# A change to a kernel

A Trainium2 kernel in raw Bass. Each change is traced through the code before it is run; then its result is given, and at the end why.

## The inputs

The reference program's inputs, by name, type and shape:

~~~text
x: float32 [8, 256, 512]
ctx_2048: float32 [8, 256, 512]
L0_xattn_ssm_kernel: float32 [32, 512]
L0_xattn_D: float32 [32]
L0_ffn_gate_w: float32 [16, 512]
L0_ffn_w_gate: float32 [16, 512, 352]
L0_ffn_w_up: float32 [16, 512, 352]
L0_ffn_w_down: float32 [16, 352, 512]
L0_ffn_sw_gate: float32 [512, 704]
L0_ffn_sw_up: float32 [512, 704]
L0_ffn_sw_down: float32 [704, 512]
~~~

## The kernel

This version passes the check below. Parts that the changes do not touch are left out, as marked.

~~~python
import concourse.bass as bass
from concourse import mybir
from contextlib import ExitStack
fp32 = mybir.dt.float32
fp32r = mybir.dt.float32r
bf16 = mybir.dt.bfloat16
int32 = mybir.dt.int32
ALU = mybir.AluOpType
ACT = mybir.ActivationFunctionType
AX = mybir.AxisListType
P = 128
PASSES = ((0, 0), (0, 1), (1, 0))
def wait(eng, sem, value):
    if not (isinstance(value, int) and value <= 0):
        eng.wait_ge(sem, value)
def xattn_moe_kernel(nc, x, ctx, taps, skip, gate_w, w_gate, w_up, w_down, sw_gate, sw_up, sw_down, out):
    B, ROWS, L = x.shape
    H = taps.shape[0]
    HD = ROWS // H
    E, _, I = w_gate.shape
# ... lines 21 to 23 left out
    LB = L // P
    GH = 4
# ... lines 26 to 28 left out
    TT = GR // TR
    GT = TT * P
    PAIRS = HD * (HD + 1) // 2
    PW = PAIRS * B
    POFF = [B * sum(HD - d for d in range(s)) for s in range(HD + 1)]
# ... lines 34 to 39 stand in the diff
    REST = SK[-1]
    UP = IS + E
    EJ = -(-I // P)
    EK = [min(P, I - j * P) for j in range(EJ)]
    HALVES = CAP // P
    NT = NG * TT
    TE = NT * E
# ... lines 47 to 53 stand in the diff
    xn_g = xn_dram.rearrange("(b g t r) l -> g t r b l", b=B, t=TT, r=TR)
    out_g = out.rearrange("b (g t r) l -> g t r b l", t=TT, r=TR)
    out_rows = out.rearrange("b r l -> (b r) l")
# ... lines 57 to 59 left out
    with es:
        def sem(name):
            return es.enter_context(nc.semaphore(name))
# ... lines 63 to 86 left out
        carrier_d = place("carrier_d", [P, 2], fp32)
# ... lines 88 to 92 left out
        xstat = place("xstat", [P, TT, 6], fp32)
        xmv = place("xmv", [P, TT, 2], fp32)
        xve = place("xve", [P, TT], fp32)
        xrs = place("xrs", [P, TT], fp32)
        xnm = place("xnm", [P, TT], fp32)
# ... lines 98 to 130 left out
        kv = place("kv", [P, 2, KB, PW], fp32)
        kv_more = []
        kvh_at = cursor[0]
        kvh = place("kvh", [P, 2, KB, PW], fp32r)
        kvl = place("kvl", [P, 2, KB, PW], fp32r)
        kvl_end = cursor[0]
        for n in range(2):
            cursor[0] = kvh_at + (2 * n + 1) * KB * PW * 4
            kv_more.append(place(f"kv_more{n}", [P, LB, PW], fp32))
        assert cursor[0] <= kvl_end
        cursor[0] = kvl_end
        toep, tlast, tstep = [], [], []
        for n in range(2):
            toep_at = cursor[0]
            toep.append(place(f"toep{n}", [P, 2, L], fp32r))
# ... lines 146 to 148 left out
        zs = place("zs", [P, PW], fp32)
# ... lines 150 to 155 left out
        pad = place("pad", [H, TW], fp32)
        skip_t = place("skip_t", [H, 1], fp32)
        steps_of = place("steps_of", [H, 2, 2 * P], fp32)
        assert cursor[0] <= prod_end
        cursor[0] = xT_at
        padhl = place("padhl", [H, 2, TW], fp32r)
# ... lines 162 to 165 left out
        stephl = place("stephl", [H, 2, 2, 2 * P], fp32r)
# ... lines 167 to 215 left out
        mb = es.enter_context(nc.psum_tensor("mb", [P, 2, 512], fp32))
        weighed = [yo, xn]
# ... lines 218 to 226 stand in the diff
        ctx_in, x_in = sem("ctx_in"), sem("x_in")
        toep_in = [sem("toep_in0"), sem("toep_in1")]
# ... lines 229 to 235 left out
        steps_hl, steps_out = sem("steps_hl"), sem("steps_out")
# ... lines 237 to 241 left out
        x_stat, x_rs, x_nrm = sem("x_stat"), sem("x_rs"), sem("x_nrm")
# ... lines 243 to 245 left out
        kv_m, kv_l = sem("kv_m"), sem("kv_l")
        kv_h = sem("kv_h")
        conv = sem("conv")
# ... lines 249 to 282 left out
        def raw_shared(piece):
            if piece == 2:
# ... lines 285 to 294 stand in the diff
        BY_HALVES = (0, 1, 2, GH, GH + 1)
        FIRST_POOL = 3
        def gu_bank(g, i):
            if isinstance(g, int) and g == NG - 1 and i in (2, 3):
                return yb[:, 2 * i - 3, :]
            return gu[:, i % 2, :]
        def by_halves(n):
            return isinstance(n, int) and n in BY_HALVES
        FIRST_HOMES = {1: ((gu, 0), (yb, 0)), 2: ((yb, 2), (gu, 0)), GH: ((gu, 0), (yb, 0)),
                       GH + 1: ((yb, 2), (yb, 0))}
        def home(n, half):
            return FIRST_HOMES.get(n, ((yb, 0), (yb, 2)))[half] if isinstance(n, int) else ((yb, 0), (yb, 2))[half]
# ... lines 307 to 313 left out
        def _(sp):
            def load_group(g, parts="cx"):
                for t in range(TT):
                    if "c" in parts:
                        sp.dma_start(c_t[:, t, :], c_g[g, t]).then_inc(ctx_in, 16)
                for t in range(TT):
                    if "x" in parts:
                        landed = x_more if isinstance(g, int) and g == 1 else x_in
                        sp.dma_start(x_t[:, bass.ds(g % 3, 1), t, :].rearrange("p s l -> p (s l)"),
                                     x_g[g, t]).then_inc(landed, 16)
            def load_toep(n, k):
                h = toep_dram[n]
                if plain(n):
                    src = bass.AP(h.tensor, h.offset, [[1, P], [TW, 2], [1, L]])
                    sp.dma_start(toep[k][:].bitcast(fp32), src).then_inc(toep_in[k], 16)
                else:
                    src = bass.AP(h.tensor, h.offset + P, [[1, P], [TW, 2], [1, L - P]])
                    sp.dma_start(tlast[k][:].bitcast(fp32), src).then_inc(toep_in[k], 16)
                    h = step_dram[n]
                    src = bass.AP(h.tensor, h.offset, [[1, P], [2 * P, 4], [1, P]])
                    sp.dma_start(tstep[k][:].rearrange("p h d c -> p (h d) c").bitcast(fp32), src)\
                        .then_inc(toep_in[k], 16)
# ... lines 336 to 342 stand in the diff
                    sp.dma_start(raw_shared(piece)[:, 0:IS], sw_gate[rows, :]).then_inc(swraw_in[piece], 16)
                    sp.dma_start(raw_shared(piece)[:, IS:2 * IS], sw_up[rows, :]).then_inc(swraw_in[piece], 16)
# ... lines 345 to 352 left out
            def store(dst_g, src, g, done, signal, count):
                for t in range(TT):
                    wait(sp, done, count + t + 1)
                    sp.dma_start(dst_g[g, t], src[:, t, :]).then_inc(signal, 16)
            def steps(g, heads, post, chunk, ahead):
                for hl in range(GH):
                    if heads:
                        n = GH * g + hl
                        if not (isinstance(n, int) and n + 2 >= H):
                            sp.wait_ge(conv, n + 1)
                            load_toep(n + 2, hl % 2)
                    if hl == 0 and post:
                        store(xn_g, xn, g - 1, t_nrm, xn_out, TT * (g - 1))
                    if hl == 0 and chunk:
                        store(out_g, yo, g - 2, dn_ok, out_out, TT * (g - 2))
                    if hl == 1 and ahead:
                        wait(sp, x1_ok, TT * g)
                        wait(sp, c_tr, TT * (g + 2))
# ... lines 371 to 380 stand in the diff
            sp.wait_ge(c_tr, TT)
            load_group(1, parts="c")
            load_shared(0)
            load_first(2)
            load_first(3)
            load_shared(1)
# ... lines 387 to 401 stand in the diff
            low_done(sp, 2)
            load_shared(LB + 1)
            sp.wait_ge(conv, 5)
            load_toep(6, 0)
            store(xn_g, xn, 0, t_nrm, xn_out, 0)
            sp.wait_ge(conv, 6)
            load_toep(7, 1)
            sp.wait_ge(x1_ok, TT)
            sp.wait_ge(c_tr, TT * 3)
            load_group(3)
            sp.wait_ge(conv, 7)
            load_toep(8, 0)
            low_done(sp, LB)
            load_shared(LB + 2)
            sp.wait_ge(conv, 8)
            load_toep(9, 1)
# ... lines 418 to 431 left out
            sp.wait_ge(conv, H)
# ... lines 433 to 457 left out
        def _(pe):
            def transposes(dst, src):
                for c in range(LB):
                    last = pe.transpose(dst[:, c * P:(c + 1) * P], src(c), ident[:])
                return last
            def free(n, half):
                if isinstance(n, int) and n < GH + 2:
# ... lines 465 to 474 left out
                elif half == 0:
                    wait(pe, d_mul, n)
            def joined(n, s):
# ... lines 478 to 481 left out
                def terms(lb, parts):
                    for i, (m, taps_of) in enumerate(parts):
                        for a, b in PASSES:
                            last = pe.matmul(yb[:, lb, 0:PW], taps_of(a), (kvh, kvl)[b][:, s, m, :],
                                             start=(i == 0 and (a, b) == PASSES[0]),
                                             stop=(i == len(parts) - 1 and (a, b) == PASSES[-1]))
                    return last
                terms(3, ((LB, block(2)),)).then_inc(z_mm, 1)
                terms(0, ((0, block(0)),))
                terms(1, ((0, block(1)), (1, block(0))))
# ... lines 492 to 498 stand in the diff
                        pe.wait_ge(kv0_m, 2)
                    else:
# ... lines 501 to 513 stand in the diff
                for lb in range(LB):
# ... lines 515 to 531 stand in the diff
                    for i, (m, a, b) in enumerate(steps):
                        d = (LB - 1 - lb + m) * P
                        rhs = (kvh, kvl)[b]
                        last = pe.matmul(bank[:, at, 0:PW], toep[s][:, a, d:d + P], rhs[:, s, m, :],
                                         start=(i == 0), stop=(i == len(steps) - 1))
                last.then_inc(conv, 1)
# ... lines 538 to 543 left out
            def prep_q(g):
                wait(pe, lg_ok, g - 1)
                for t in range(TT):
                    pe.wait_ge(x_nrm, TT * g + t + 1)
                    pe.wait_ge(k_ev, TT * g + t + 1)
                    transposes(mb[:, t, :], lambda c: xq[:, t, (LB - 1 - c) * P:(LB - c) * P]).then_inc(q_tr, 1)
            def mixed_out(g, nq, tiles=range(TT)):
                for t in tiles:
                    wait(pe, q_ev, TT * nq + t + 1)
                    pe.wait_ge(d_sum, GH * g + (t + 1) * GH // TT)
                    last = transposes(mb[:, t, :], lambda c: oT[:, LB - 1 - c, t * P:(t + 1) * P])
                    last.then_inc(o_tr, 1)
# ... lines 556 to 560 left out
            def router_waits(g):
                pe.wait_ge(lgT_ok, g + 1)
                pe.wait_ge(n_l, TT * g + TT)
                if not isinstance(g, int) or g < NG - 1:
                    pe.wait_ge(k_ev, TT * g + TT * 2)
            def router(g):
                at = SK[-1]
                for t in range(TT):
                    last = pe.transpose(mb[:, 1, t * E:(t + 1) * E], lgT[at:at + E, t * P:(t + 1) * P],
                                        ident[at:at + E, at:at + E])
                last.then_inc(lg_tr, 1)
            def gate_up(g, i, parts=range(2)):
                j = ORDER[i]
                bank = gu_bank(g, i)
                if isinstance(g, int) and g == 0 and i == 0:
# ... lines 576 to 582 left out
                elif isinstance(g, int) and g == NG - 1:
# ... lines 584 to 592 left out
                for u in parts:
                    m = SK[j] + (E if j == SJ - 1 and u == 0 else 0)
                    for c in range(LB):
                        for a, b in PASSES:
                            col = u * UP + j * P
                            last = pe.matmul(bank[0:m, u * GT:(u + 1) * GT], sw[:, c, a, col:col + m],
                                             xT[:, c, b, :], start=(c == 0 and (a, b) == PASSES[0]),
                                             stop=(c == LB - 1 and (a, b) == PASSES[-1]))
                if 1 in parts:
                    last.then_inc(gu_mm, 1)
            def down(g, tiles=range(TT), chunks=range(-1, SJ - 1)):
                last_chunk = isinstance(g, int) and g == NG - 1
                sums = mb if last_chunk else gu
                later_chunk = isinstance(g, int) and g == NG - 2
                if isinstance(g, int) and g == 0:
# ... lines 608 to 637 left out
            def steps(g, prep, post, chunk):
                if chunk:
                    convolve(GH * g, 0)
                    mixed_out(g - 1, g)
                    down(g - 2)
# ... lines 643 to 650 stand in the diff
                if post:
                    gate_up(g - 1, 0)
                    gate_up(g - 1, 1)
                convolve(GH * g + 2, 2)
# ... lines 655 to 659 left out
                if prep and chunk:
                    prep_q(g + 1)
                if not prep:
                    mixed_out(g, g, [0])
                convolve(GH * g + 3, 3)
                if post:
                    gate_up(g - 1, 4)
                if prep and not chunk:
                    prep_q(g + 1)
                if post:
                    gate_up(g - 1, 5)
            def idle_products(count):
                for _ in range(count):
                    pe.matmul(gu[:, 1, 0:P], ident[:], ident[:], start=True, stop=True)
# ... lines 674 to 681 stand in the diff
            pe.wait_ge(k_ev, 2 * TT)
            for c in range(LB):
                last = pe.transpose(mb[:, 0, c * E:(c + 1) * E], gate_rows[:, c * P:(c + 1) * P], ident[0:E, 0:E])
            last.then_inc(gate_t, 1)
            convolve(2, 2)
            convolve(3, 3)
            pe.wait_ge(gate_h, 1)
            pe.wait_ge(gate_l, 1)
            prep_q(1)
# ... lines 691 to 696 left out
            mixed_out(NG - 1, NG - 1, [1])
# ... lines 698 to 724 left out
            def rows_t(e, k):
                pe.wait_ge(rows_in[k], 16 * HALVES * ((e - k) // 2) + 16 * HALVES if isinstance(e, int)
                           else e * (8 * HALVES) + (16 - 8 * k) * HALVES)
                if isinstance(e, int) and e == 0:
# ... lines 729 to 733 left out
            def expert_gu(e, k, j):
# ... lines 735 to 740 left out
                if isinstance(e, int) and e == 0 and j == TT:
# ... lines 742 to 817 left out
        def _(act):
            def split_shared(piece):
                if piece < LB:
                    act.wait_ge(swraw_in[piece], 32)
                    raw = raw_shared(piece)
                    act.activation(sw[:, piece, 0, 0:IS], raw[:, 0:IS], ACT.Copy)
                    act.activation(sw[:, piece, 0, UP:UP + IS], raw[:, IS:2 * IS], ACT.Copy).then_inc(sw_h, 1)
                else:
                    act.wait_ge(sd_in[(piece - LB) % 2], 32 * ((piece - LB) // 2 + 1)
                                + (16 if piece == SW_PIECES - 1 else 0))
                    for h in range(2):
                        j = 2 * (piece - LB) + h
                        m = SK[j] if j < SJ - 1 else 2 * REST
                        last = act.activation(sd[0:m, j, 0, :], raw_down(piece)[0:m, h, :], ACT.Copy)
                    last.then_inc(sw_h, 1)
            def norm(dst, src, t, rs, nb, signal):
                act.activation(dst, src, ACT.Identity, bias=nb[:, t:t + 1], scale=rs[:, t:t + 1]).then_inc(signal, 1)
# ... lines 835 to 847 left out
            def evacuate(dst, g, arrived, signal, free, free_at):
                for t in range(TT):
# ... lines 850 to 852 left out
                    act.activation(tile, mb[:, t, :].rearrange("p (c w) -> p c w", c=LB), ACT.Copy).then_inc(signal, 1)
            def round_kv(n, s):
                act.wait_ge(kv_m, n)
                if isinstance(n, int) and n == GH + 1:
                    act.wait_ge(conv, n - 2)
                elif not whole(n - 2):
                    act.wait_ge(conv, n - 1)
                nb = LB if plain(n) else KB
                act.activation(kvh[:, s, 0:nb, :], kv[:, s, 0:nb, :], ACT.Copy).then_inc(kv_h, 1)
            def copy_z(n):
                if not plain(n):
                    act.wait_ge(z_mm, n - (PLAIN - 1))
                    act.activation(zs[:], yb[:, 3, 0:PW], ACT.Copy).then_inc(z_cp, 1)
            def keep_logits(g):
# ... lines 867 to 869 left out
                act.activation(lgT[m:m + E, :], gu[m:m + E, 0, 0:GT], ACT.Copy).then_inc(lgT_ok, 1)
            def silu(g, i):
# ... lines 872 to 875 left out
                if i == 0 and not (isinstance(g, int) and g == NG - 1):
                    keep_logits(g)
            def round_mid(g, i):
# ... lines 879 to 882 left out
                act.activation(midh[0:m, j, :], mid[0:m, i % 2, :], ACT.Copy).then_inc(mid_h, 1)
            def round_tokens(g):
                for t in range(TT):
                    act.wait_ge(n_tr, TT * g + t + 1)
                    wait(act, gu_mm, SJ * g)
                    act.activation(xT[:, :, 0, t * P:(t + 1) * P], mb[:, t, :].rearrange("p (c k) -> p c k", c=LB),
                                   ACT.Copy).then_inc(n_h, 1)
            def keep_scores(g):
                act.wait_ge(lg_tr, g + 1)
                act.activation(logits[:, bass.ds(g, 1), :].rearrange("p a e -> p (a e)"), mb[:, 1, 0:TT * E],
                               ACT.Copy).then_inc(lg_ok, 1)
# ... lines 894 to 900 left out
            def first_steps():
                split_shared(LB)
                norm_tokens(0)
                act.wait_ge(taps_out, 16)
                act.wait_ge(steps_out, 16)
                round_tokens(0)
                round_kv(GH + 2, 0)
# ... lines 908 to 911 left out
                round_kv(GH + 3, 1)
# ... lines 913 to 917 left out
                round_kv(GH + 4, 0)
# ... lines 919 to 922 left out
                round_kv(GH + 5, 1)
            def steps(g, prep):
                round_kv(GH * g + 2, 0)
# ... lines 926 to 930 left out
                round_kv(GH * g + 3, 1)
# ... lines 932 to 937 left out
                if prep:
                    round_kv(GH * g + 4, 0)
# ... lines 940 to 947 left out
                if prep:
                    round_kv(GH * g + 5, 1)
# ... lines 950 to 954 left out
            act.dma_start(tap_rows[:], taps).then_inc(taps_in, 16)
            act.dma_start(skip_t[:], skip.rearrange("(h a) -> h a", a=1)).then_inc(skip_in, 16)
# ... lines 957 to 965 stand in the diff
            evacuate(kT, 1, c_tr, k_ev, kv_m, 0)
            split_shared(0)
            act.wait_ge(gate_t, 1)
            act.activation(sw[:, :, 0, IS:UP], mb[:, 0, 0:LB * E].rearrange("p (c e) -> p c e", c=LB),
                           ACT.Copy).then_inc(gate_h, 1)
# ... lines 971 to 977 stand in the diff
            first_steps()
            steps(2, True)
# ... lines 980 to 992 left out
            act.activation(tot_b[:].rearrange("p (e n) -> p e n", n=NT),
                           run_b[:].rearrange("p (e n) -> p e n", n=NT)[:, :, NT - 1:NT].broadcast_to([P, E, NT]),
                           ACT.Copy).then_inc(rt_tot, 1)
            def split_w(e, k, c):
                act.wait_ge(raw_in[k], 32 * ((e - k) // 2) + 32 if isinstance(e, int) else e * 16 + (32 - 16 * k))
                wait(act, e_mm, EJ * e - EJ)
                act.activation(ew[k][:, c, 0, :], raw_w[k][:, c, :], ACT.Copy).then_inc(ew_h, 1)
            def split_d(e, k):
                act.wait_ge(rawd_in[k], 32 * ((e - k) // 2) + 32 if isinstance(e, int) else e * 16 + (32 - 16 * k))
                wait(act, e_dn, HALVES * e - HALVES)
                act.activation(ed[k][:, 0:2, 0, :], raw_d[k][:, 0:2, :], ACT.Copy)
                act.activation(ed[k][0:EK[2], 2, 0, :], raw_d[k][0:EK[2], 2, :], ACT.Copy).then_inc(ed_h, 1)
            def weigh(e, k):
                if isinstance(e, int) and e == 0:
# ... lines 1007 to 1009 left out
                for h in range(HALVES):
                    act.wait_ge(e_dn, HALVES * e + h + 1)
                    wait(act, added, 16 * HALVES * (e - 1))
                    act.activation(weighed[k][:, h, :], mb[:, h, :], ACT.Copy, scale=slot_wts[:, e, h:h + 1]).then_inc(e_ok, 1)
            def round_rows(e, k):
                for h in range(HALVES):
                    act.wait_ge(g_tr, HALVES * e + h + 1)
                    wait(act, e_mm, EJ * e - EJ)
                    act.activation(xgT[k][:, :, 0, h * P:(h + 1) * P],
                                   yb[:, h, :].rearrange("p (c n) -> p c n", c=LB), ACT.Copy).then_inc(g_h, 1)
# ... lines 1020 to 1024 left out
            def e_round(e, k, j):
# ... lines 1026 to 1028 left out
                act.activation(midh[0:m, EJ * k + j, :], mid[0:m, s, :], ACT.Copy).then_inc(e_midh, 1)
# ... lines 1030 to 1070 left out
        def _(pool):
# ... lines 1072 to 1080 left out
            pool.memset(pad[:], 0.0).then_inc(pad_ok, 1)
# ... lines 1082 to 1096 left out
            def inverse_x(g):
                inverse(xrs, xnb, xve, xnm, x_pow, x_stat, g + 1, x_nrm, x_rs)
            def inverse_t(g):
                inverse(trs, tnb, tve, tnm, t_pow, t_stat, g + 1, t_nrm, t_rs)
            def pairs(n, g, hl):
                s = hl % 2
# ... lines 1103 to 1111 stand in the diff
                    w = (HD - d) * B
                    last = pool.tensor_tensor(to[:, :, POFF[d]:POFF[d] + w], src[:, :, 0:w],
                                              src[:, :, d * B:HD * B], ALU.mult)
                if plain(n):
                    last.then_inc(kv_m, 1)
                else:
                    last.then_inc(kv_p, 1)
# ... lines 1119 to 1125 stand in the diff
                    pool.wait_ge(conv, n - 1)
                pool.wait_ge(kv_m, n)
                nb = LB if plain(n) else KB
                pool.tensor_tensor(kvl[:, s, 0:nb, :], kv[:, s, 0:nb, :], kvh[:, s, 0:nb, :].bitcast(fp32), ALU.subtract)\
                    .then_inc(kv_l, 1)
            def low_mid(g, i):
# ... lines 1132 to 1135 left out
                pool.tensor_tensor(midl[0:m, j, :], mid[0:m, i % 2, :], midh[0:m, j, :].bitcast(fp32), ALU.subtract)\
                    .then_inc(mid_l, 1)
            def low_rest(g):
                pool.wait_ge(mid_h, SJ * g + 1)
                pool.tensor_tensor(midh[REST:2 * REST, SJ - 1, :], mid[0:REST, 0, :],
                                   midh[0:REST, SJ - 1, :].bitcast(fp32), ALU.subtract).then_inc(rest_l, 1)
            def split_shared(piece):
                pool.wait_ge(sw_h, piece + 1)
                if piece == LB:
                    pool.tensor_tensor(sd[:, 0:2, 1, :], raw_down(piece), sd[:, 0:2, 0, :].bitcast(fp32),
                                       ALU.subtract).then_inc(sw_lp, 1)
                    return
                for to, at in ((0, 0), (UP, IS)):
                    last = pool.tensor_tensor(sw[:, piece, 1, to:to + IS], raw_shared(piece)[:, at:at + IS],
                                              sw[:, piece, 0, to:to + IS].bitcast(fp32), ALU.subtract)
                last.then_inc(sw_lp, 1)
            def first_steps():
                inverse_t(0)
                split_shared(3)
                pairs(GH + 2, 1, 2)
                low_kv(GH + 2, 0)
# ... lines 1157 to 1163 stand in the diff
                pairs(GH + 4, 2, 0)
                low_mid(0, 2)
                inverse_x(2)
                low_mid(0, 3)
                low_kv(GH + 4, 0)
# ... lines 1169 to 1171 left out
                low_kv(GH + 5, 1)
            def steps(g, prep, rest=True):
# ... lines 1174 to 1178 left out
                low_kv(GH * g + 2, 0)
                pairs(GH * g + 3, g, 3)
                low_kv(GH * g + 3, 1)
# ... lines 1182 to 1184 left out
                if prep:
                    inverse_x(g + 1)
                    low_kv(GH * g + 4, 0)
                    pairs(GH * g + 5, g + 1, 1)
                low_mid(g - 1, 2)
# ... lines 1190 to 1203 stand in the diff
                    inverse_x(0)
                w = (HD - d) * B
                last = pool.tensor_tensor(kv[:, 0, 0:LB, POFF[d]:POFF[d] + w], kT[:, 0, :, 0:w],
# ... lines 1207 to 1210 left out
            pairs(3, 0, 3)
            pairs(GH, 1, 0)
# ... lines 1213 to 1219 stand in the diff
            first_steps()
            steps(2, True, False)
# ... lines 1222 to 1227 left out
            parts = [0]
            def weights(i):
# ... lines 1230 to 1232 left out
                def step(ins):
                    parts[0] += 1
                    ins.then_inc(rt_step, 1)
                    pool.wait_ge(rt_step, parts[0])
# ... lines 1237 to 1240 left out
                step(pool.tensor_tensor(left, w, part(3), ALU.subtract))
                step(pool.tensor_copy(part(4), left))
                step(pool.tensor_tensor(w, left, part(4), ALU.subtract))
# ... lines 1244 to 1254 left out
            def scatter(e, k):
                wait(pool, added, 16 * HALVES * e)
                if isinstance(e, int) and e == 0:
# ... lines 1258 to 1272 left out
            pool.wait_ge(conv, H)
# ... lines 1274 to 1290 left out
        def _(dve):
            links = [0]
            def link(ins):
                links[0] += 1
                ins.then_inc(chain, 1)
                dve.wait_ge(chain, links[0])
            def split_shared(piece):
                dve.wait_ge(sw_h, piece + 1)
                if piece < LB:
                    for to, at in ((0, 0), (UP, IS)):
                        last = dve.tensor_tensor(sw[:, piece, 1, to:to + IS], raw_shared(piece)[:, at:at + IS],
                                                 sw[:, piece, 0, to:to + IS].bitcast(fp32), ALU.subtract)
                    last.then_inc(sw_l, 1)
                else:
                    for h in range(2):
                        j = 2 * (piece - LB) + h
                        m = SK[j] if j < SJ - 1 else 2 * REST
                        last = dve.tensor_tensor(sd[0:m, j, 1, :], raw_down(piece)[0:m, h, :],
                                                 sd[0:m, j, 0, :].bitcast(fp32), ALU.subtract)
                    last.then_inc(sw_l, 1)
            def stats(tile, st, mv, ve, nm, signal, tiles=range(TT)):
                for t in tiles:
                    dve.bn_stats(st[:, t, :], tile(t))
                if TT - 1 not in tiles:
                    return
                dve.drain()
                for t in range(TT):
                    dve.bn_aggr(mv[:, t, :], st[:, t, :])
                dve.drain()
                dve.tensor_scalar(nm[:], mv[:, :, 0:1].rearrange("p t a -> p (t a)"), -1.0, None, ALU.mult)
                dve.tensor_scalar(ve[:], mv[:, :, 1:2].rearrange("p t a -> p (t a)"), EPS, None, ALU.add)\
                    .then_inc(signal, 1)
            def x_tile(g, t):
# ... lines 1324 to 1344 stand in the diff
                else:
                    dve.wait_ge(conv, n + 1)
                dve.wait_ge(q_ev, TT * g + TT)
                wait(dve, d_sum, n)
                if not plain(n):
                    dve.wait_ge(z_ok, n - (PLAIN - 1))
                q = qT[:, bass.ds(g % 2, 1), :, hl * HD * B:(hl + 1) * HD * B].rearrange("p s c w -> p (s c) w")
                def blocks(lo, hi, bank=yb, at=0):
                    for d in range(HD):
                        w = (HD - d) * B
                        pair = bank[:, at:at + hi - lo, POFF[d]:POFF[d] + w].rearrange("p c (a u) -> p c a u", u=2)
                        first = q[:, lo:hi, 0:w].rearrange("p c (a u) -> p c a u", u=2)
                        second = q[:, lo:hi, d * B:HD * B].rearrange("p c (a u) -> p c a u", u=2)
                        last = dve.tensor_tensor(prod[:, lo:hi, d * B // 2:HD * B // 2, d, :], pair, first, ALU.mult)
                        if d:
                            last = dve.tensor_tensor(prod[:, lo:hi, 0:w // 2, HD - d, :], pair, second, ALU.mult)
                    return last
                if by_halves(n) and n == GH:
                    blocks(LB // 2, LB, *home(n, 1)).then_inc(d_half, 1)
# ... lines 1364 to 1369 stand in the diff
                    blocks(0, LB).then_inc(d_mul, 1)
            def add_up(n, g, hl):
                dve.wait_ge(d_mul, n + 1)
                wait(dve, o_tr, TT * g)
                dve.tensor_reduce(oT[:, :, hl * HD * B:(hl + 1) * HD * B].rearrange("p c (a u) -> p c a u", u=2),
                                  prod[:].rearrange("p c a i u -> p c a u i"), AX.X, ALU.add)\
                    .then_inc(d_sum, 1)
            def add_x(g, tiles=range(TT)):
                if isinstance(g, int) and g == 0:
                    low_done(dve, 2)
                if isinstance(g, int) and g == 1:
                    low_done(dve, LB + 1)
                for t in tiles:
                    dve.wait_ge(o_tr, TT * g + t + 1)
                    wait(dve, dn_ok, TT * (g - 1))
                    dve.tensor_tensor(x1_tile(g, t), mb[:, t, ::-1], x_tile(g, t), ALU.add).then_inc(x1_ok, 1)
                dve.wait_ge(x1_ok, TT * g + tiles[-1] + 1)
                wait(dve, t_rs, g)
                dve.tensor_copy(carrier_d[:, 0:1], carrier_d[:, 1:2])
                stats(lambda t: x1_tile(g, t), tstat, tmv, tve, tnm, t_stat, tiles)
            def low_tokens(g):
                for t in range(TT):
# ... lines 1392 to 1394 left out
                    dve.tensor_tensor(xT[:, :, 1, cols], mb[:, t, :].rearrange("p (c n) -> p c n", c=LB),
                                      xT[:, :, 0, cols].bitcast(fp32), ALU.subtract).then_inc(n_l, 1)
            def middle(g, i):
# ... lines 1398 to 1400 left out
                last_group = isinstance(g, int) and g == NG - 1
# ... lines 1402 to 1408 left out
            def low_rest(g):
                dve.wait_ge(mid_h, SJ * g + 1)
                wait(dve, dn_mm, TT * g)
                dve.tensor_tensor(midh[REST:2 * REST, SJ - 1, :], mid[0:REST, 0, :],
                                  midh[0:REST, SJ - 1, :].bitcast(fp32), ALU.subtract).then_inc(rest_l, 1)
            def low_mid(g, i):
# ... lines 1415 to 1417 left out
                dve.tensor_tensor(midl[:, j, :], mid[:, i % 2, :], midh[:, j, :].bitcast(fp32), ALU.subtract)\
                    .then_inc(last_l, 1)
            def chunk_sum(g, tiles=range(TT)):
                for t in tiles:
                    dve.wait_ge(dn_mm, TT * g + t + 1)
                    wait(dve, out_out, 16 * TT * g)
                    sums = mb if isinstance(g, int) and g == NG - 1 else gu
                    dve.tensor_tensor(yo[:, t, :], sums[:, t, :], x1_tile(g, t), ALU.add).then_inc(dn_ok, 1)
            def scores(i):
                tiles = ROUND[i]
                dve.wait_ge(lg_ok, tiles.stop // TT)
                src = logits[:].rearrange("p g (t e) -> p (g t) e", e=E)[:, tiles, :]
                link(dve.tensor_reduce(r_max[:, tiles], src, AX.X, ALU.max))
                dve.tensor_tensor(rep[:, tiles, 0:E], src,
                                  r_max[:, tiles].unsqueeze(2).broadcast_to([P, width(tiles), E]),
                                  ALU.subtract).then_inc(rt, 1)
# ... lines 1434 to 1440 left out
            def slot_columns():
# ... lines 1442 to 1444 left out
                link(dve.memset(col(2), 1.0))
                link(dve.memset(reset[:].rearrange("p (e n) -> p e n", n=NT)[:, :, 0:1], 0.0))
            def find(i):
# ... lines 1448 to 1451 left out
                link(last)
            def choose(i):
                tiles = ROUND[i]
                dve.tensor_reduce(r_sum[:, tiles], top8[:, tiles, 0:TOPK], AX.X, ALU.add)
                link(dve.memset(top8[:, tiles, TOPK:8], -1.0))
                for t in range(tiles.start, tiles.stop):
                    last = dve.match_replace(rep[:, t, :], top8[:, t, :], scp[:, t, :], -2.0)
                link(last)
                link(dve.tensor_tensor(by_tile(chosen_b, tiles), rep[:, tiles, 0:E], scp[:, tiles, 0:E],
                                       ALU.not_equal))
            def rates(i):
                tiles = ROUND[i]
                link(dve.tensor_reduce(r_all[:, tiles], scp[:, tiles, 0:E], AX.X, ALU.add))
                link(dve.scalar_tensor_tensor(out=r_sum[:, tiles], in0=r_all[:, tiles], scalar=1e-20,
# ... lines 1466 to 1470 left out
            def rank_of(first, last):
                cols = slice(first * NT, last * NT)
                dve.wait_ge(rt_mm, 1)
                link(dve.scalar_tensor_tensor(out=rank[:, cols], in0=yb[:, 0, cols], scalar=1.0, in1=chosen_b[:, cols],
                                              op0=ALU.add, op1=ALU.mult))
            def places(first, last):
                cols = slice(first * NT, last * NT)
                link(dve.tensor_scalar(upper[:, cols], rank[:, cols], float(P + 1), None, ALU.is_ge))
                dve.scalar_tensor_tensor(out=rank_in[:, cols], in0=upper[:, cols], scalar=-float(P), in1=rank[:, cols],
                                         op0=ALU.mult, op1=ALU.add)
                dve.scalar_tensor_tensor(out=in_half[:, 0, cols], in0=rank[:, cols], scalar=1.0, in1=upper[:, cols],
                                         op0=ALU.is_ge, op1=ALU.subtract)
                link(dve.scalar_tensor_tensor(out=in_half[:, 1, cols], in0=rank[:, cols], scalar=float(CAP),
# ... lines 1484 to 1491 left out
            def head(n, g, hl):
                multiply(n, g, hl)
                add_up(n, g, hl)
            def gate_low():
                dve.wait_ge(gate_h, 1)
                dve.tensor_tensor(sw[:, :, 1, IS:UP], mb[:, 0, 0:LB * E].rearrange("p (c e) -> p c e", c=LB),
                                  sw[:, :, 0, IS:UP].bitcast(fp32), ALU.subtract).then_inc(gate_l, 1)
            def first_steps():
                add_x(0, [0])
                add_x(0, [1])
                multiply(GH, 1, 0)
                low_tokens(0)
                add_up(GH, 1, 0)
                multiply(GH + 1, 1, 1)
                middle(0, 0)
                add_up(GH + 1, 1, 1)
                middle(0, 1)
                multiply(GH + 2, 1, 2)
                middle(0, 2)
                add_up(GH + 2, 1, 2)
                prep_stats(2)
                middle(0, 3)
                multiply(GH + 3, 1, 3)
                middle(0, 4)
                add_up(GH + 3, 1, 3)
# ... lines 1517 to 1519 left out
            def steps(g, prep):
# ... lines 1521 to 1523 left out
                multiply(GH * g, g, 0)
                chunk_sum(g - 2, [0])
                add_up(GH * g, g, 0)
                chunk_sum(g - 2, [1])
                low_tokens(g - 1)
                for hl in range(1, GH):
                    multiply(GH * g + hl, g, hl)
                    middle(g - 1, 2 * hl - 2)
                    add_up(GH * g + hl, g, hl)
                    if hl == 1:
                        low_rest(g - 1)
                    middle(g - 1, 2 * hl - 1)
                    if hl == 1:
                        if prep:
                            prep_stats(g + 1)
# ... lines 1539 to 1541 left out
                    if hl == 2 and not prep:
                        add_x(g, [0])
            dve.memset(carrier_d[:], 0.0)
            dve.wait_ge(consts, N_INDEX)
            dve.tensor_scalar(row_i[:, 1:2], row_i[:, 0:1], B - 1, None, ALU.bitwise_and)
            link(dve.tensor_scalar(row_i[:, 2:3], row_i[:, 0:1], B.bit_length() - 1, None, ALU.logical_shift_right))
            link(dve.tensor_copy(row_f[:], row_i[:]))
            dve.tensor_scalar(later_row[:], col_i[:], row_f[:, 0:1], None, ALU.is_gt)
            dve.tensor_scalar(earlier_b[:], colmod_i[:], row_f[:, 1:2], None, ALU.is_gt)
            link(dve.tensor_scalar(same_b[:], colmod_i[:], row_f[:, 1:2], None, ALU.is_equal))
            dve.tensor_scalar(iota_c[:], col_i[:], 1.0, None, ALU.add)
            link(dve.tensor_tensor(before_in_b[:], same_b[:], later_row[:], ALU.mult))
            link(dve.tensor_tensor(own_b[:], before_in_b[:], same_b[:], ALU.subtract))
            dve.wait_ge(taps_in, 16)
            dve.wait_ge(pad_ok, 1)
            link(dve.tensor_copy(pad[:, 0:L], tap_rows[:, ::-1]))
            dve.wait_ge(skip_in, 16)
            dve.tensor_tensor(pad[:, L - 1:L], pad[:, L - 1:L], skip_t[:], ALU.add).then_inc(pad_whole, 1)
            dve.wait_ge(pad_whole, 1)
            link(dve.tensor_copy(padhl[:, 0, :], pad[:]))
            dve.tensor_tensor(padhl[:, 1, :], pad[:], padhl[:, 0, :].bitcast(fp32), ALU.subtract).then_inc(taps_hl, 1)
            prep_stats(0)
            dve.wait_ge(k_ev, 1)
            for d in range(FIRST_POOL):
                w = (HD - d) * B
# ... lines 1567 to 1576 stand in the diff
            head(3, 0, 3)
            first_steps()
            steps(2, True)
# ... lines 1580 to 1609 left out
            def low_w(e, k, c):
                dve.wait_ge(ew_h, LB * e + c + 1)
                wait(dve, e_mm, EJ * e - EJ)
                dve.tensor_tensor(ew[k][:, c, 1, :], raw_w[k][:, c, :], ew[k][:, c, 0, :].bitcast(fp32),
                                  ALU.subtract).then_inc(ew_l, 1)
            def low_rows(e, k):
                for h in range(HALVES):
# ... lines 1617 to 1619 left out
                    dve.tensor_tensor(xgT[k][:, :, 1, cols], yb[:, h, :].rearrange("p (c n) -> p c n", c=LB),
                                      xgT[k][:, :, 0, cols].bitcast(fp32), ALU.subtract).then_inc(g_l, 1)
# ... lines 1622 to 1628 left out
            def e_low(e, k, j):
# ... lines 1630 to 1632 left out
                dve.tensor_tensor(midl[0:m, EJ * k + j, :], mid[0:m, s, :],
                                   midh[0:m, EJ * k + j, :].bitcast(fp32), ALU.subtract).then_inc(e_midl, 1)
            def low_d(e, k):
                dve.wait_ge(ed_h, e + 1)
                wait(dve, e_dn, HALVES * e - HALVES)
                dve.tensor_tensor(ed[k][:, 0:2, 1, :], raw_d[k][:, 0:2, :], ed[k][:, 0:2, 0, :].bitcast(fp32),
                                   ALU.subtract)
                dve.tensor_tensor(ed[k][0:EK[2], 2, 1, :], raw_d[k][0:EK[2], 2, :],
                                   ed[k][0:EK[2], 2, 0, :].bitcast(fp32), ALU.subtract).then_inc(ed_l, 1)
# ... lines 1642 to 1715 left out
def kernel(**inputs):
# ... lines 1717 to 1722 left out
    for name in _INS:
        a = _np.ascontiguousarray(inputs[name])
        arrays[f"in_{name}_dram"] = a
        args.append(nc.dram_tensor(f"in_{name}_dram", a.shape, _mybir.dt.from_np(a.dtype), kind="ExternalInput").ap())
    for i, (shape, dtype) in enumerate(_OUTS):
        dt = _mybir.dt.from_np(_np.dtype(dtype))
        args.append(nc.dram_tensor(f"out_{i}_dram", shape, dt, kind="ExternalOutput").ap())
# ... lines 1730 to 1733 left out
~~~

## The check

Each version is built for the chip and then run in the instruction-level simulator with its race detector on. The run must end, and the outputs must be finite and agree with the reference within bounds. A version can fail by a data race, a semaphore race, a deadlock, NaN or inf, wrong values, a read of memory that it has not written, or a refusal by the build. The simulator fills memory that was never written with NaN and refuses most reads of bytes that still belong to an earlier tile.

## Change 1, to the kernel above

~~~diff
--- before.py
+++ after.py
@@ -34,6 +34,7 @@
     TW = P + L
     KB = LB + 1
     PLAIN = 3 * GH
+    WHOLE = GH + 1
     SJ = -(-IS // P)
     SK = [min(P, IS - j * P) for j in range(SJ)]
     ORDER = [SJ - 1] + list(range(SJ - 1))
@@ -47,7 +48,7 @@
     FAR = float(1 << 20)
     toep_dram = nc.dram_tensor("toeplitz_taps", [H, 2, TW], fp32).ap()
     step_dram = nc.dram_tensor("tap_steps", [H, 4, 2 * P], fp32).ap()
-    first_dram = nc.dram_tensor("first_taps", [GH, TW], fp32).ap()
+    first_dram = nc.dram_tensor("first_taps", [WHOLE, TW], fp32).ap()
     xn_dram = nc.dram_tensor("normalised_tokens", [T, L], fp32).ap()
     x_g = x.rearrange("b (g t r) l -> g t r b l", t=TT, r=TR)
     c_g = ctx.rearrange("b (g t r) l -> g t r b l", t=TT, r=TR)
@@ -218,9 +219,8 @@
         egu = [gu[:, 0, :], gu[:, 1, :], yb[:, 3, :]]
         taps_in, taps_out = sem("taps_in"), sem("taps_out")
         skip_in, x_more = sem("skip_in"), sem("x_more")
-        steps_d, steps_h = sem("steps_d"), sem("steps_h")
         pad_whole, first_out = sem("pad_whole"), sem("first_out")
-        first_in = [sem(f"first_in{n}") for n in range(GH)]
+        first_in = [sem(f"first_in{n}") for n in range(WHOLE)]
         gate_in = sem("gate_in")
         swraw_in = [sem(f"swraw_in{piece}") for piece in range(LB)]
         sd_in = [sem("sd_in0"), sem("sd_in1")]
@@ -285,10 +285,10 @@
                 return x1[:].rearrange("p a t l -> p (a t l)")[:, 0:2 * IS]
             return sw_raw[:, piece % 2 if piece < 2 else 0, :]
         def whole(n):
-            return isinstance(n, int) and n < GH
+            return isinstance(n, int) and n < WHOLE
         def whole_kv(n):
-            if n < 2:
-                return kv[:, n, 0:LB, :]
+            if n < 2 or n == GH:
+                return kv[:, n % 2, 0:LB, :]
             return kv_more[n - 2][:]
         def plain(n):
             return isinstance(n, int) and n < PLAIN
@@ -336,7 +336,7 @@
             def load_first(n):
                 h = first_dram[n]
                 src = bass.AP(h.tensor, h.offset, [[1, P], [1, L]])
-                sp.dma_start(toep[n % 2][:, n // 2, :].bitcast(fp32), src).then_inc(first_in[n], 16)
+                sp.dma_start(toep[n % 2][:, n // 2 % 2, :].bitcast(fp32), src).then_inc(first_in[n], 16)
             def load_shared(piece):
                 if piece < LB:
                     rows = slice(piece * P, (piece + 1) * P)
@@ -371,10 +371,10 @@
                         load_group(g + 2)
             load_group(0, parts="c")
             load_group(0, parts="x")
-            load_group(1, parts="x")
             sp.dma_start(gate_rows[:], gate_w).then_inc(gate_in, 16)
             sp.wait_ge(first_out, 16)
             load_first(0)
+            load_group(1, parts="x")
             load_first(1)
             sp.wait_ge(taps_hl, 1)
             sp.dma_start(toep_dram, padhl[:].bitcast(fp32)).then_inc(taps_out, 16)
@@ -387,15 +387,15 @@
             load_shared(2)
             sp.wait_ge(steps_hl, 1)
             sp.dma_start(step_dram, stephl[:].rearrange("n h d c -> n (h d) c").bitcast(fp32)).then_inc(steps_out, 16)
-            sp.wait_ge(conv, 3)
-            sp.wait_ge(taps_out, 16)
-            load_toep(4, 0)
+            sp.wait_ge(conv, 1)
+            load_first(GH)
             sp.wait_ge(sw_h, 1)
             low_done(sp, 0)
             load_shared(3)
             sp.wait_ge(c_tr, TT * 2)
             load_group(2)
             sp.wait_ge(conv, 4)
+            sp.wait_ge(taps_out, 16)
             load_toep(5, 1)
             load_shared(LB)
             sp.wait_ge(sw_h, 3)
@@ -492,7 +492,7 @@
                 terms(2, ((1, step(1)), (2, block(0))))
                 pe.wait_ge(z_cp, n - (PLAIN - 1))
                 terms(3, ((0, step(0)), (2, block(1)), (3, block(0)))).then_inc(conv, 1)
-            def convolve(n, hl, between=None, at_block=LB // 2):
+            def convolve(n, hl, between=None):
                 s = hl % 2
                 if whole(n):
                     if n == 0:
@@ -501,13 +501,14 @@
                         pe.wait_ge(kv_m, n)
                     pe.wait_ge(first_in[n], 16)
                 else:
-                    pe.wait_ge(kv_h, n + 1 - GH)
-                    pe.wait_ge(kv_l, n + 1 - GH)
+                    pe.wait_ge(kv_h, n + 1 - WHOLE)
+                    pe.wait_ge(kv_l, n + 1 - WHOLE)
                     if plain(n):
-                        pe.wait_ge(toep_in[s], 16 * ((n - GH - s) // 2 + 1))
+                        pe.wait_ge(toep_in[s], 16 * ((n - GH - s) // 2 + s))
                     else:
-                        pe.wait_ge(toep_in[s], 16 * n - (16 * s + 8 * PLAIN + 8 * GH - 32))
+                        pe.wait_ge(toep_in[s], 16 * n - (8 * PLAIN + 8 * GH - 16))
                 free(n, 0)
+                turns = between if isinstance(between, dict) else {LB // 2: between} if between else {}
                 if not plain(n):
                     joined(n, s)
                     return
@@ -515,17 +516,16 @@
                     if lb == LB // 2:
                         if by_halves(n):
                             last.then_inc(conv_half, 1)
-                        if between and at_block == LB // 2:
-                            between()
+                    if lb in turns:
+                        turns[lb]()
+                    if lb == LB // 2:
                         free(n, 1)
-                    elif between and lb == at_block:
-                        between()
                     bank, at = home(n, lb // 2)
                     at += lb % 2
                     if whole(n):
                         for m in range(lb + 1):
                             d = (LB - 1 - lb + m) * P
-                            last = pe.matmul(bank[:, at, 0:PW], toep[s][:, n // 2, d:d + P].bitcast(fp32),
+                            last = pe.matmul(bank[:, at, 0:PW], toep[s][:, n // 2 % 2, d:d + P].bitcast(fp32),
                                              whole_kv(n)[:, m, :], start=(m == 0), stop=(m == lb))
                         continue
                     steps = [(m, a, b) for m in range(lb + 1) for a, b in PASSES]
@@ -643,8 +643,8 @@
                     normalised(g - 1)
                     convolve(GH * g + 1, 1)
                 else:
-                    convolve(GH * g, 0, lambda: mixed_out(g - 1, g, [0]))
-                    mixed_out(g - 1, g, [1])
+                    convolve(GH * g, 0, {LB // 2: lambda: mixed_out(g - 1, g, [0]),
+                                         LB - 1: lambda: mixed_out(g - 1, g, [1])})
                     convolve(GH * g + 1, 1, lambda: normalised(g - 1))
                 if prep:
                     prep_ctx(g + 1)
@@ -674,8 +674,8 @@
             pe.wait_ge(consts, N_IDENT)
             idle_products(5)
             prep_ctx(0)
-            idle_products(16)
-            convolve(0, 0, lambda: prep_q(0), 1)
+            idle_products(17)
+            convolve(0, 0, {1: lambda: prep_q(0)})
             prep_ctx(1)
             convolve(1, 1)
             pe.wait_ge(gate_in, 16)
@@ -957,9 +957,7 @@
             act.wait_ge(consts, N_HALF)
             act.activation(ready[:], half_neg[:, 0:1], ACT.Copy)
             act.wait_ge(pad_whole, 1)
-            act.dma_start(first_dram, pad[0:GH, :]).then_inc(first_out, 16)
-            act.wait_ge(steps_d, 2)
-            act.activation(stephl[:, 0, :, :], steps_of[:], ACT.Copy).then_inc(steps_h, 1)
+            act.dma_start(first_dram, pad[0:WHOLE, :]).then_inc(first_out, 16)
             evacuate(kT, 0, c_tr, k_ev, c_tr, 0)
             norm_q(0)
             evacuate(qT, 0, q_tr, q_ev, q_tr, 0)
@@ -971,7 +969,6 @@
             split_shared(1)
             split_shared(2)
             norm_q(1)
-            round_kv(GH, 0)
             round_kv(GH + 1, 1)
             evacuate(qT, 1, q_tr, q_ev, d_mul, 0)
             split_shared(3)
@@ -1103,9 +1100,11 @@
                 pool.wait_ge(k_ev, TT * g + TT)
                 if isinstance(n, int) and GH <= n < GH + 2:
                     pool.wait_ge(conv, n - GH + 1)
+                elif isinstance(n, int) and n == GH + 2:
+                    pool.wait_ge(conv, n - 1)
                 elif not whole(n):
-                    pool.wait_ge(kv_h, n - 1 - GH)
-                    pool.wait_ge(kv_l, n - 1 - GH)
+                    pool.wait_ge(kv_h, n - 1 - WHOLE)
+                    pool.wait_ge(kv_l, n - 1 - WHOLE)
                 to = whole_kv(n) if whole(n) else kv[:, s, 0:LB, :]
                 src = kT[:, bass.ds(g % 2, 1), :, hl * HD * B:(hl + 1) * HD * B].rearrange("p s c w -> p (s c) w")
                 for d in range(HD):
@@ -1119,7 +1118,7 @@
                     pool.wait_ge(kv_p, n - (PLAIN - 1))
                     pool.tensor_tensor(kv[:, s, LB, :], kv[:, s, 0, :], kv[:, s, 1, :], ALU.add).then_inc(kv_m, 1)
             def low_kv(n, s):
-                pool.wait_ge(kv_h, n + 1 - GH)
+                pool.wait_ge(kv_h, n + 1 - WHOLE)
                 if isinstance(n, int) and n == GH + 1:
                     pool.wait_ge(conv, n - 1)
                 elif not whole(n - 2):
@@ -1157,7 +1156,7 @@
                 pairs(GH + 3, 1, 3)
                 split_shared(LB)
                 low_kv(GH + 3, 1)
-                pool.wait_ge(kv_l, GH)
+                pool.wait_ge(kv_l, 2 * GH - WHOLE)
                 low_rest(0)
                 pool.wait_ge(rest_l, 1)
                 low_mid(0, 1)
@@ -1190,14 +1189,6 @@
                 low_mid(g - 1, 3)
                 if prep:
                     low_kv(GH * g + 5, 1)
-            pool.wait_ge(pad_whole, 1)
-            pool.tensor_tensor(steps_of[:, 0, :], pad[:, 0:2 * P], pad[:, P:3 * P], ALU.subtract).then_inc(steps_d, 1)
-            pool.tensor_tensor(steps_of[:, 1, :], pad[:, 2 * P:4 * P], pad[:, P:3 * P], ALU.subtract)\
-                .then_inc(steps_d, 1)
-            pool.wait_ge(steps_d, 2)
-            pool.wait_ge(steps_h, 1)
-            pool.tensor_tensor(stephl[:, 1, :, :], steps_of[:], stephl[:, 0, :, :].bitcast(fp32), ALU.subtract)\
-                .then_inc(steps_hl, 1)
             pool.wait_ge(k_ev, 1)
             for d in range(FIRST_POOL, HD):
                 if d == HD - 2:
@@ -1213,7 +1204,6 @@
             inverse_x(1)
             pairs(GH + 1, 1, 1)
             split_shared(0)
-            low_kv(GH, 0)
             split_shared(2)
             low_kv(GH + 1, 1)
             split_shared(1)
@@ -1324,21 +1314,21 @@
                 return x_t[:, bass.ds(g % 3, 1), t, :].rearrange("p s l -> p (s l)")
             def x1_tile(g, t):
                 return x1[:, bass.ds(g % 2, 1), t, :].rearrange("p s l -> p (s l)")
-            def prep_stats(g):
+            def prep_stats(g, tiles=range(TT)):
                 if isinstance(g, int) and g == 1:
                     dve.wait_ge(x_more, 32)
                 else:
                     dve.wait_ge(x_in, 32 * g if not isinstance(g, int) or g else 32)
                 wait(dve, x_rs, g)
                 dve.tensor_copy(carrier_d[:, 0:1], carrier_d[:, 1:2])
-                stats(lambda t: x_tile(g, t), xstat, xmv, xve, xnm, x_stat)
+                stats(lambda t: x_tile(g, t), xstat, xmv, xve, xnm, x_stat, tiles)
             def join(n):
                 if not plain(n):
                     dve.wait_ge(conv, n + 1)
                     dve.wait_ge(z_cp, n - (PLAIN - 1))
                     both = yb[:, 2:LB, 0:PW]
                     dve.tensor_tensor(both, both, zs[:].unsqueeze(1).broadcast_to([P, 2, PW]), ALU.add).then_inc(z_ok, 1)
-            def multiply(n, g, hl):
+            def multiply(n, g, hl, between=None):
                 join(n)
                 if by_halves(n) and n != GH:
                     dve.wait_ge(conv_half, BY_HALVES.index(n) + 1)
@@ -1364,6 +1354,8 @@
                     blocks(0, LB // 2, *home(n, 0)).then_inc(d_mul, 1)
                 elif by_halves(n):
                     blocks(0, LB // 2, *home(n, 0)).then_inc(d_half, 1)
+                    if between:
+                        between()
                     dve.wait_ge(conv, n + 1)
                     blocks(LB // 2, LB, *home(n, 1)).then_inc(d_mul, 1)
                 else:
@@ -1567,10 +1559,16 @@
                 last = dve.tensor_tensor(kv[:, 0, 0:LB, POFF[d]:POFF[d] + w], kT[:, 0, :, 0:w],
                                          kT[:, 0, :, d * B:HD * B], ALU.mult)
             last.then_inc(kv0_m, 1)
-            prep_stats(1)
+            dve.tensor_tensor(steps_of[:, 0, :], pad[:, 0:2 * P], pad[:, P:3 * P], ALU.subtract)
+            link(dve.tensor_tensor(steps_of[:, 1, :], pad[:, 2 * P:4 * P], pad[:, P:3 * P], ALU.subtract))
+            link(dve.tensor_copy(stephl[:, 0, :, :], steps_of[:]))
+            dve.tensor_tensor(stephl[:, 1, :, :], steps_of[:], stephl[:, 0, :, :].bitcast(fp32), ALU.subtract)\
+                .then_inc(steps_hl, 1)
             dve.wait_ge(steps_hl, 1)
             dve.wait_ge(first_out, 16)
-            head(0, 0, 0)
+            prep_stats(1, [0])
+            multiply(0, 0, 0, lambda: prep_stats(1, [1]))
+            add_up(0, 0, 0)
             head(1, 0, 1)
             gate_low()
             head(2, 0, 2)
~~~

### Trace

1. The hunks, in diff order.
   - `WHOLE = GH + 1` = 5. `first_dram` grows to 5 rows, and `first_in` to 5 semaphores. `steps_d` and `steps_h` go.
   - `whole` covers heads 0..4, and `whole_kv(4)` is `kv[:, 0, 0:LB]`.
   - `load_first` uses `n // 2 % 2`. SP moves `load_group(1, "x")`, loads head 4 after `conv` 1, drops `load_toep(4, 0)`, and moves the `taps_out` wait.
   - `convolve`: rebased `kv_h`, `kv_l` and `toep_in` counts, and a `turns` dictionary. The second `mixed_out` moves into head 4. 17 idle products replace 16.
   - ACT: the DMA of `pad` covers 5 rows. The `stephl` copy and `round_kv(GH, 0)` go.
   - Pool: new waits in `pairs` and `low_kv`, `kv_l` 3 in place of 4, and the steps block and `low_kv(GH, 0)` go.
   - DVE: `prep_stats` is split by tile, `multiply` gains `between`, and the steps block arrives.

2. Taps of head 4. `load_first(4)` writes `toep[0][:, 0, :]`. Its last reader is head 0 (`0 // 2 % 2` = 0), and `sp.wait_ge(conv, 1)` follows that head's last matmul. Head 2 reads `toep[0][:, 1]`, which is disjoint. The source row 4 comes from `pad[0:WHOLE, :]`, and SP has already waited `first_out` 16. PE waits `first_in[4]` 16 and reads index `4 // 2 % 2` = 0. The next overwrite, `load_toep(6, 0)`, waits `conv` 5. `load_toep(5, 1)` waits `conv` 4, so heads 1 and 3 are finished. These close.

3. `toep_in` counts. Slot 0 now receives heads 6, 8, 10; slot 1 receives 5, 7, 9, 11.
   - n=5: 16*(0+1)=16, the first load. n=6: 16*(1+0)=16. n=7: 32. n=10: 48. n=11: 16*(3+1)=64.
   - From n=12 each load adds 32. n=12 needs 48+32=80, and the formula gives 192-(96+32-16)=80. n=13 needs 96 and gets 208-112=96. n=14 gives 112, n=15 gives 128; both match.

4. Does head 4's fp32 product have its own slot? `pairs(4)` writes `kv[:, 0]` after `conv` 1, so head 0 has read it. PE waits `kv_m` 4, which the in-order pool increments reach at `pairs(4)`. `pairs(5)` writes `kv[:, 1]` after `conv` 2. `pairs(6)` overwrites `kv[:, 0]`, and the new branch waits `conv` n-1 = 5, head 4's end. `pairs(7)` waits `kv_h` 1 and `kv_l` 1, which are head 5's split. `pairs(8)` waits 2 and 2, head 6's. All are covered.

5. `kvh` and `kvl` slots. `kv_more0` lies on `kvh` slot 1 and `kv_more1` on `kvl` slot 1 (offsets 1 and 3 of `KB*PW*4`). `round_kv(5, 1)` waits `conv` 3, so head 2 is done; `low_kv(5, 1)` waits `conv` 4, so head 3 is done. `round_kv(6, 0)` and `low_kv(6, 0)` now skip a `conv` wait because `whole(4)` holds. Does somebody still read slot 0? Head 4 no longer uses it and no `kv_more` covers it. For n=7, `whole(5)` is false, so `conv` 6 is awaited.

6. Split counts. `kv_h` and `kv_l` begin with head 5: PE asks 1 for n=5 and 2 for n=6, and `low_kv` asks n-4. `pool.wait_ge(kv_l, 3)` follows `low_kv` of 5, 6 and 7, exactly three increments.

7. The steps block on DVE. `steps_of` rows 0 and 1 are written, the second under `link`; DVE's queue is strict FIFO, and a chain wait precedes `tensor_copy`. That copy is linked too before the subtract reads `stephl[:, 0]`. `pad` was finished under the `pad_whole` wait. The copy into fp32r matches the form used for `padhl`, and the operands are SBUF tensors on the same `H` partitions. `steps_hl` still gets one increment and SP waits 1. `pad` and `steps_of` share memory with `prod`: `dve.wait_ge(steps_hl, 1)` and `first_out` 16 precede `multiply(0...)`, the first `prod` write. ACT's `round_tokens(0)` into `xT` still waits `taps_out` and `steps_out`.

8. Split statistics. `prep_stats(1, [0])` runs `bn_stats` on tile 0 and returns, since `TT - 1` is not in the list (two tiles, as `mb`'s two banks and the 32 of `x_more` imply). The second call does tile 1, drains, aggregates both and increments `x_stat` once. `wait(dve, x_rs, 1)` needs `inverse_x(0)`, whose input came from `prep_stats(0)`. `x_more` 32 comes from SP after `first_out`, which needs `pad_whole`, set earlier on DVE. No loop.

9. Could head 0 stall? In the `prep_stats(1, [1])` between its halves DVE waits neither `conv` 1 nor later PE work. PE's `prep_q(0)` at block 1 needs `x_nrm` 1 and 2, from `inverse_x(0)`. Head 0 then completes, releasing `pairs(4)` and `inverse_x(1)`.

10. Head 4 with both turns. At lb=2 `conv_half` is signalled, tile 0 of `mixed_out(0, 1)` runs, then `free(4, 1)`. At lb=3 tile 1 runs, needing `q_ev` 4 and `d_sum` 4. `d_sum` 4 is DVE's `add_up` of head 3, issued before `first_steps`. `q_ev` 4 needs ACT past `round_kv(5, 1)`: `kv_m` 5 and `conv` 3. Neither needs head 4's end. The body of `free` is left out, but its position is kept. Transposes go to `mb` banks, while block 3 accumulates in `yb` bank 1, opened afterwards with `start`. `last` is convolve's own variable, so `conv` rides on the block 3 matmul.

11. Is there a cycle from `pairs(6)` waiting `conv` 5? Pool ahead of it: `low_kv(5, 1)` needs `conv` 4; `inverse_t(0)` needs `t_stat`, after `o_tr` 2, which PE produces inside head 4. Head 4 asks pool for nothing later than `pairs(5)`. It ends, and `pairs(6)` proceeds. Head 6 comes after head 5, whose split precedes this point on both engines.

12. Removed SP wait `conv` 3. `load_shared(3)` still has `low_done(sp, 0)` and `load_group(2)` still has `c_tr` 4 for the `c_t` reuse. Whether `gate_rows` or another early tile lies under `x_t` slot 2 or `sw_raw` is set in left-out placement lines; nothing printed shows such an overlap.

13. Weighing. No printed count is off. The riskiest access is the pool write of `kv[:, 0]` for head 6 against head 4's direct matmul reads, closed by `pool.wait_ge(conv, n - 1)`. What remains is the hidden aliasing that the old `conv` 3 may have covered. The forecast is that the version passes.

Verdict before the run: it passes the check (chance of passing: 85 in 100).

### Result

The version failed with a data race.

~~~text
RaceCondition: Single-core race (core 0)
WRITE(carrier_d_60) without proper synchronization with prior op WRITE(carrier_d_60) which is DVE instruction #29, but this WRITE is only synchronized with DVE instructions through #28.
Prior Instruction I-7022 : DVE TensorCopy wait:S[x_rs]>=1 out=[dt.float32@carrier_d_60_set:[[2, 128], [1, 1]]] in=[dt.float32@carrier_d_60_set+1:[[2, 128], [1, 1]]] 
Current Instruction I-7043 : DVE TensorCopy wait:S[x_rs]>=1 out=[dt.float32@carrier_d_60_set:[[2, 128], [1, 1]]] in=[dt.float32@carrier_d_60_set+1:[[2, 128], [1, 1]]] 
~~~

## Trying a fix

The message names two DVE `TensorCopy` writes of column 0 of `carrier_d`, both waiting `x_rs` 1. The prior one is DVE instruction #29; the current one is synchronized only through #28. Both come from `dve.tensor_copy(carrier_d[:, 0:1], carrier_d[:, 1:2])` in `prep_stats`, which the change calls twice for group 1. The first call, tiles `[0]`, leaves `stats` at its early `return`, before either `dve.drain()`. Head 0's first blocks follow, and their waits do not cover that copy; the second `x_rs` 1 was already met. Step 8 missed this write. A repair can complete the first part before the second starts. A drain at the early return does so with the function's own means and keeps the split. `add_x` also returns there, but its `x1_ok` wait already orders its copies.

~~~diff
--- before.py
+++ after.py
@@ -1303,4 +1303,5 @@
                     dve.bn_stats(st[:, t, :], tile(t))
                 if TT - 1 not in tiles:
+                    dve.drain()
                     return
                 dve.drain()
~~~

The drain stands after the first copy and `bn_stats`, so the second write of `carrier_d` follows their completion, as `bn_aggr` already follows `bn_stats`. It changes no semaphore count and no space, and waits only on DVE's earlier work, so it adds no cycle. `add_x` gains a harmless drain. The remaining risk is a later fault, chiefly aliasing in left-out lines that the removed `conv` 3 wait may have covered. Passing is likely. Chance of passing: 83 in 100.

The patched version passed the check.

The run confirms the cause: with `dve.drain()` at the early `return`, the version passes (it was not run on a chip). The patch orders the two copies, which removes the reported race, but adds more order than needed: `add_x(0, [0])`, already ordered by its `x1_ok` wait, drains too. For the reported race only the first copy had to be complete before the second, not the whole first part. A drain in `prep_stats` after its `stats` call, which was not run, would leave `add_x` alone.

## Why change 1 failed

The rule of the check, from the message and the run that passed, is that a second write of the same bytes on DVE needs a wait or a drain that covers the first. Before the change each `prep_stats` call covered both tiles, so its own drains came after its copy and before the next call's.

On a chip (not run) harm is not expected: the Trainium skill's PSUM page gives the Vector queue as strict FIFO, and both copies store the 0.0 of `dve.memset(carrier_d[:], 0.0)`; no printed line uses column 0 as input.

The trace in hindsight. Step 8 went wrong. It said the first call "runs `bn_stats` on tile 0 and returns", and skipped the line before `stats`, which the split runs twice. It checked semaphore values and a possible loop, never the repeated write. The early `return` stood above both drains, and the waits before the second call cover only earlier DVE work, so the printed code showed that no drain or covering wait stood between the two copies.

The passing kernel's `add_x(0, [0])` and `add_x(0, [1])` repeat the same copy safely. The second call first adds a tile with `.then_inc(x1_ok, 1)` and then runs `dve.wait_ge(x1_ok, TT * g + tiles[-1] + 1)`, a wait on a DVE instruction later than the first copy. `prep_stats` has no such self-wait.

Step 13 placed the remaining risk in hidden aliasing, which these results do not bear out: the patched version passed with the `conv` 3 wait still gone. The recounted `toep_in` values of step 3 and the three `kv_l` increments of step 6 hold.

To carry over. When a helper on DVE is split into calls per tile, list every write it makes that is not indexed by tile, and check that between the repeats lies a drain or a wait that covers the first write, be it on the increment of that write, on one of a later compute instruction of that engine, or through another engine that waited for such an increment, above all where an early `return` skips the drain.
